# Transformer forward pass with causal attention, quantised linear layer and local attention

A Trainium2 kernel in raw Bass, and a series of changes to it. Each change is traced through the code, then its result is given.

A `Fori` loop runs over two batch elements, and the work is cut into stages such as `project`, `attend`, `linear` and `local_attention`. Each stage is a `Block` in which every engine has its own instruction stream, and the semaphores that `Stage` hands out by name are what orders them. In `attend`, TensorE computes masked scores in a first pass, VectorE takes row maxima and splits them into three bf16 rows, and DMAs place those rows in partitions 96 to 98 of the query stack. A second pass computes the scores with keys on partitions and the maxima included, ScalarE exponentiates them into the two-slot buffer `probs`, and `pv` multiplies by values that carry a column of ones for the denominators. `local_attention` instead normalises its probabilities in `pr` before they are transposed, using reciprocals of the sums that ScalarE accumulates.

## The inputs

The reference program's inputs, by name, type and shape:

~~~text
L0_attn_x: float32 [2, 2048, 256]
L0_attn_Wq: float32 [256, 256]
L0_attn_Wk: float32 [256, 256]
L0_attn_Wv: float32 [256, 256]
L0_attn_Wo: float32 [256, 256]
L0_ffn_weight: float32 [256, 256]
L0_ffn_bias: float32 [256]
L0_ffn_delta_w: float32 [256, 8]
L0_ffn_delta_act: float32 [1]
L1_attn_Wq_down: float32 [256, 1024]
L1_attn_Wk_down: float32 [256, 1024]
L1_attn_Wv_down: float32 [256, 1024]
L1_attn_Wq_up_c: float32 [64, 8]
L1_attn_Wq_up_e: float32 [64, 8]
L1_attn_Wk_up_c: float32 [64, 8]
L1_attn_Wk_up_e: float32 [64, 8]
L1_attn_Wv_up: float32 [64, 16]
L1_attn_Wc: float32 [256, 256]
L1_ffn_wqkv: float32 [2, 256, 1536]
L1_ffn_q_scale: float32 [2, 64]
L1_ffn_k_scale: float32 [2, 64]
L1_ffn_wo: float32 [2, 512, 256]
L1_ffn_ln_g: float32 [2, 256]
L1_ffn_ln_b: float32 [2, 256]
L1_ffn_w1: float32 [2, 256, 1364]
L1_ffn_b1: float32 [2, 1364]
L1_ffn_w2: float32 [2, 682, 256]
L1_ffn_b2: float32 [2, 256]
~~~

## The kernel

This version passes the check below. Parts that the changes do not touch are left out, as marked.

~~~python
from contextlib import ExitStack
import numpy as np
import concourse.bass as bass
from concourse import mybir
F32 = mybir.dt.float32
BF16 = mybir.dt.bfloat16
I32 = mybir.dt.int32
ALU = mybir.AluOpType
ACT = mybir.ActivationFunctionType
AX = mybir.AxisListType
B, T, C = 2, 2048, 256
P = 128
NT = T // P
KT = C // P
CH = 512
NCH = T // CH
TPC = CH // P
NEG = -1e30
EPS = 1e-5
H, D = 16, 16
GH = 4
NG = H // GH
VW = D + 1
PARTS = 3
Q_PART = [0, 0, 1, 0, 1, 2]
K_PART = [0, 1, 0, 2, 1, 0]
NS = len(Q_PART)
KS = NS * D
LAT = 64
BLK = 32
NB = C // BLK
TINY = 1e-30
EXPONENT = 0x7F800000
FP4_MAX = 6.0
ROUND = 1.5 * 2.0 ** 23 * 0.5
DEPTH, LH, LD = 2, 8, 64
INNER = LH * LD
NP = LH // 2
HID = 682
NHT = -(-HID // P)
HLAST = HID - (NHT - 1) * P
ITEMS = [(g, c) for g in range(NG) for c in (range(NCH) if g % 2 == 0 else reversed(range(NCH)))]
STEPS = [(n, g, c, kt) for n, (g, c) in enumerate(ITEMS) for kt in range(TPC * (c + 1))]
ITEM_END = {s: n for s, (n, g, c, kt) in enumerate(STEPS) if kt == TPC * (c + 1) - 1}
TURN_LAG = 2
ROWS_LAG = 4
RATE = 1.0
def first_pass_slots():
    slots = []
    for n, (g, c) in enumerate(ITEMS):
        own = []
        for j in range(GH):
            own += [(n, (j, 1, i, cc)) for i in range(TPC) for cc in range(c)]
            own += [(n, (j, heads, i, c)) for i, heads in enumerate((4, 2, 1, 1)) if j % heads == 0]
        slots += own[:TURN_LAG] + ([(n - 1, "maxima")] if n else []) + own[TURN_LAG:]
    slots.append((len(ITEMS) - 1, "maxima"))
    fixed = 128
    cost = [fixed + (CH if what == "maxima" or what[3] < ITEMS[n][1] else what[1] * (what[2] + 1) * P)
            for n, what in slots]
    work = [GH * (fixed + CH - max(0, kt - TPC * c) * P) for n, g, c, kt in STEPS]
    slots_to, work_to = np.cumsum(cost), np.concatenate([[0], np.cumsum(work)])
    due = {}
    for n in range(len(ITEMS)):
        first = next(s for s, step in enumerate(STEPS) if step[0] == n)
        due[max(0, first - ROWS_LAG)] = slots.index((n, "maxima")) + 1
    plan, taken = [], 0
    for s in range(len(STEPS) + 1):
# ... lines 68 to 74 left out
SLOTS, SLOTS_TO = first_pass_slots()
LAST_SLOT = {n: m for m, (n, what) in enumerate(SLOTS) if len(what) == 4}
def steps_slots(s):
    return list(range(SLOTS_TO[s + 1], SLOTS_TO[s + 2]))
class Stage:
    def __init__(self, nc, pool, names):
        self.nc = nc
        names = names.split()
        while len(pool) < len(names):
            pool.append(nc.alloc_semaphore(f"stage_sem{len(pool)}"))
        self.by_name = dict(zip(names, pool))
    def __getitem__(self, name):
        return self.by_name[name]
# ... lines 88 to 91 left out
def scratch(k, ctx):
    def sb(name, shape, dt=F32):
        k["names"].append(name)
        n = k["names"].count(name)
        return ctx.enter_context(k["nc"].sbuf_tensor(name if n == 1 else f"{name}_{n}", shape, dt))
    return sb
def program(nc, a, out):
    pool = []
    ps = nc.alloc_psum_tensor("banks", [P, 8, CH], F32)
    x = nc.alloc_sbuf_tensor("x_tok", [P, NT + 1, C], F32)
    identf = nc.alloc_sbuf_tensor("identf", [P, P], F32)
    identb = nc.alloc_sbuf_tensor("identb", [P, P], BF16)
    mask_qk = nc.alloc_sbuf_tensor("mask_qk", [P, P], BF16)
    mask_kq = nc.alloc_sbuf_tensor("mask_kq", [P, P], BF16)
    wqk1 = nc.alloc_sbuf_tensor("wqk1", [P, KT, NG, P], F32)
    wrot1 = nc.alloc_sbuf_tensor("wrot1", [P, KT, NG, P], F32)
    wv1 = nc.alloc_sbuf_tensor("wv1", [P, KT, C], F32)
    wq_lin = nc.alloc_sbuf_tensor("wq_lin", [P, KT, C], F32)
    act_factor = nc.alloc_sbuf_tensor("act_factor", [P, 1], F32)
# ... lines 111 to 114 left out
    with nc.Fori(0, B) as b:
# ... lines 116 to 119 left out
        with nc.sbuf_tensor("x_mid", [P, NT + 1, C], F32) as x2, nc.sbuf_tensor("x_kept", [P, NT, C], F32) as keep:
# ... lines 121 to 125 left out
def prepare(k):
    nc, a, ps, x = k["nc"], k["a"], k["ps"], k["x"]
    identf = k["identf"]
    S = Stage(nc, k["pool"], "consts wdown wup wlin zeroed masks wT wT_out fold built folded copied q chain wlT tan")
    NL = H * LAT // P
    with ExitStack() as ctx:
# ... lines 132 to 140 left out
        Q = [sb(f"qw{i}", [P, KT * C]) for i in range(3)]
        small = [sb(f"qs{i}", [P, KT * NB]) for i in range(3)]
        KINDS = [(0, 0, "wqk1", 0), (1, 1, "wqk1", 1), (0, 3, "wrot1", 0), (1, 4, "wrot1", 1), (2, 2, "wv1", 0)]
        NTR = 3 * NL
        with nc.Block() as block:
# ... lines 146 to 167 left out
            def _(pool):
                pool.memset(x[:, 0, :], 0.0).then_inc(S["zeroed"], 1)
                pool.memset(upbd[:, :, :], 0.0).then_inc(S["zeroed"], 1)
            @block.scalar
            def _(act):
                act.wait_ge(S["wlin"], 64)
                act.activation(small[0][:, :], dl[:, :], ACT.Tanh, scale=4.0).then_inc(S["tan"], 1)
                act.activation(da[:, :], da[:, :], ACT.Tanh, scale=4.0).then_inc(S["tan"], 1)
                act.wait_ge(S["tan"], 2)
                act.activation(dl[:, :], small[0][:, :], ACT.Exp, scale=0.5 * float(np.log(2.0))).then_inc(S["tan"], 1)
                act.activation(k["act_factor"][:, :], da[:, :], ACT.Exp, scale=0.5 * float(np.log(2.0)))\
                    .then_inc(S["tan"], 1)
                for n in range(NTR):
                    act.wait_ge(S["wT"], n + 1)
                    act.copy(wdT[:, n // NL, n % NL, :], ps[:, n % 4, 0:C]).then_inc(S["wT_out"], 1)
            @block.vector
            def _(dve):
                dve.wait_ge(S["consts"], 48)
                dve.tensor_copy(k["identb"][:, :], identf[:, :]).then_inc(S["masks"], 1)
                dve.tensor_copy(k["mask_qk"][:, :], masks[:, 0, :]).then_inc(S["masks"], 1)
                dve.tensor_copy(k["mask_kq"][:, :], masks[:, 1, :]).then_inc(S["masks"], 1)
                dve.wait_ge(S["wup"], 160)
                dve.wait_ge(S["zeroed"], 2)
                for half in range(2):
# ... lines 192 to 194 left out
                    for i in range(2):
                        src = up[r, i, D // 2:D].rearrange("p (n two) -> p n two", two=2)
                        dst = upbd[r, 3 + i, c0 + D // 2:c0 + D].rearrange("p (n two) -> p n two", two=2)
                        dve.tensor_scalar(dst[:, :, 0], src[:, :, 1], -1.0, None, ALU.mult).then_inc(S["built"], 1)
                        dve.tensor_copy(dst[:, :, 1], src[:, :, 0]).then_inc(S["built"], 1)
                dve.wait_ge(S["wlin"], 64)
# ... lines 201 to 244 left out
QUANT_STEPS = 12
def quantise(dve, done, src, n, big, small, factor, pointer, base=0):
    v = [q[:, :].rearrange("p (n e) -> p n e", e=BLK) for q in big]
    top, scale, inverse = (s[:, :] for s in small)
# ... lines 249 to 253 left out
    def wide(s):
        return s.rearrange("p (n o) -> p n o", o=1).to_broadcast([P, n, BLK])
# ... lines 256 to 284 left out
def project(k, b, layer, xT, parts, values, stacks):
    nc, a, ps, x, identf = k["nc"], k["a"], k["ps"], k["x"], k["identf"]
    S = Stage(nc, k["pool"], "x_in w_in tables ones mm ev_act ev_dve v t high rest mid low stacked")
    rot = layer == 1
    NX, NV, NQ = 2 * NCH, NT // 2, NG * NCH
# ... lines 290 to 303 left out
    with ExitStack() as ctx:
# ... lines 305 to 314 left out
        with nc.Block() as block:
            @block.sync
            def _(sp):
                if not rot:
                    for c in range(NCH):
                        sp.dma_start(x[:, 1 + c * TPC:1 + (c + 1) * TPC, :],
                                     a["L0_attn_x"][b].rearrange("(n p) c -> p n c", p=P)[:, c * TPC:(c + 1) * TPC, :])\
                            .then_inc(S["x_in"], 16)
                    for t in range(KT):
                        for i, n in enumerate("qk"):
                            sp.dma_start(wqk[:, t, :, i * 64:i * 64 + 64],
                                         a[f"L0_attn_W{n}"][t * P:(t + 1) * P, :].rearrange("p (g n) -> p g n", g=NG))\
                                .then_inc(S["w_in"], 16)
                    sp.dma_start(wv[:, :, :], a["L0_attn_Wv"].rearrange("(t p) n -> p t n", p=P)).then_inc(S["w_in"], 16)
                else:
                    sp.dma_start(tab[:, :, :], a["c_rope"].rearrange("t p n -> p t n")).then_inc(S["tables"], 16)
                for part in ("high", "mid", "low"):
                    sp.wait_ge(S[part], NCH)
                for j in range(GH):
                    load_stack(sp, parts, stacks, 0, j, S["stacked"])
                sp.wait_ge(S["stacked"], 16 * 2 * NS * GH)
            @block.tensor
            def _(pe):
# ... lines 338 to 345 left out
                if not rot:
                    pe.wait_ge(S["w_in"], 16 * 5)
                for n in range(NX, len(jobs)):
                    kind, at = jobs[n]
# ... lines 350 to 377 left out
            def _(act):
                def empty(kind):
                    for n in by_act:
                        if jobs[n][0] == kind:
                            empty_bank(act, act.copy, n).then_inc(S["ev_act"], 1)
                empty("x")
                for what, u in turns:
                    if what == "values":
                        empty("v")
                    if what == "take":
                        act.wait_ge(*v_ready(u))
                        act.copy(parts[:, u // NCH, 0, (u % NCH) * CH:(u % NCH + 1) * CH], vbuf[:, u % 2, :])\
                            .then_inc(S["high"], 1)
                    if what == "split":
                        m = u
                        act.wait_ge(S["rest"], m + 1)
                        act.copy(parts[:, m // NCH, 1, (m % NCH) * CH:(m % NCH + 1) * CH], rbuf[:, m % 2, :])\
                            .then_inc(S["mid"], 1)
            @block.vector
            def _(dve):
# ... lines 398 to 406 left out
                for what, u in turns:
                    if what == "values":
                        empty("v")
                    if what == "take":
                        c = u % NCH
                        if rot:
                            for r in range(2):
# ... lines 414 to 417 left out
                                dve.tensor_tensor(prod[:, u % 2, r, :], ps[:, n % 8, :], tab[:, r, c * CH:(c + 1) * CH],
                                                  ALU.mult).then_inc(S["ev_dve"], 1)
                        else:
                            n = place["qk", u]
# ... lines 422 to 438 left out
            def _(pool):
                pool.memset(values[:, :, :, D:VW], 1.0).then_inc(S["ones"], 1)
                pool.wait_ge(S["ones"], 1)
                pool.memset(stacks[1][KS:KS + PARTS, :, :, :], 1.0).then_inc(S["ones"], 1)
                pool.wait_ge(S["ones"], 2)
                for what, u in turns:
                    if rot and what == "take":
                        pool.wait_ge(*emptied(place["qk", 2 * u + 1]))
                        if u >= 2:
                            pool.wait_ge(S["high"], u - 1)
                            pool.wait_ge(S["rest"], u - 1)
                        pool.tensor_tensor(vbuf[:, u % 2, :], prod[:, u % 2, 0, :], prod[:, u % 2, 1, :], ALU.add)\
                            .then_inc(S["v"], 1)
                    if what == "split":
                        m = u
                        pool.wait_ge(S["rest"], m + 1)
                        pool.wait_ge(S["mid"], m + 1)
                        cols = slice((m % NCH) * CH, (m % NCH + 1) * CH)
                        pool.tensor_tensor(parts[:, m // NCH, 2, cols], rbuf[:, m % 2, :], parts[:, m // NCH, 1, cols],
                                           ALU.subtract).then_inc(S["low"], 1)
    S.end()
def attend(k, parts, values, o, stacks, wo, wo_in):
    nc, ps = k["nc"], k["ps"]
    identf, identb = k["identf"], k["identb"]
    S = Stage(nc, k["pool"], " ".join(f"stack{g}" for g in range(1, NG)) + " "
              + " ".join(f"rows{n}" for n in range(len(ITEMS)))
              + " ones_rows scored bank_read max_out max_split scores_kq exped pv_done cleared o_out values_in recip w_in")
    SCORE, PV, FIRST_PASS, NFP = 0, 4, 5, 3
    with ExitStack() as ctx:
        sb = scratch(k, ctx)
        stacks = [stacks, (sb("stack_q", [P, NCH, GH, CH], BF16), sb("stack_k", [P, NCH, GH, CH], BF16))]
        probs = sb("probs", [P, 2, GH, CH])
        vcur = sb("values_group", [P, 2, NT, GH, VW])
        osb = sb("o_dims", [P, CH])
        chunk_max = sb("chunk_max", [P, 2, GH, TPC, NCH])
        neg_max = sb("neg_max", [P, 2, GH * TPC])
        mT = sb("max_rows_f", [GH * TPC, 2, P])
        mrow = sb("max_rows", [GH * TPC, 2, PARTS, P], BF16)
        rden = sb("rden", [P, TPC * GH])
        with nc.Block() as block:
            @block.sync
            def _(sp):
                sp.dma_start(wo[:, :, :], wo_in.rearrange("(t p) n -> p t n", p=P)).then_inc(S["w_in"], 16)
                for n, (g, c) in enumerate(ITEMS):
                    sp.wait_ge(S["max_split"], 4 * (n + 1))
                    for i in range(PARTS):
                        sp.dma_start(stacks[g % 2][0][KS + i:KS + i + 1, c, :, :], mrow[:, n % 2, i, :])\
                            .then_inc(S[f"rows{n}"], 16)
                    turn = n % NCH - (g > 0)
                    if g + 1 < NG and 0 <= turn < 2:
                        if g:
                            sp.wait_ge(S["bank_read"], SLOTS.index((NCH * g - 1, "outputs")) + 1)
                        for j in range(GH // 2):
                            load_stack(sp, parts, stacks[(g + 1) % 2], g + 1, turn * GH // 2 + j, S[f"stack{g + 1}"])
                sp.wait_ge(S["w_in"], 16)
            @block.gpsimd
            def _(pool):
                pool.memset(stacks[1][1][KS:KS + PARTS, :, :, :], 1.0).then_inc(S["ones_rows"], 1)
            @block.tensor
            def _(pe):
                pe.sem_inc(S["pv_done"], 2)
                def first_pass(m):
                    n, what = SLOTS[m]
                    g, c = ITEMS[n]
                    if m >= NFP:
                        pe.wait_ge(S["bank_read"], m - NFP + 1)
                    bank = ps[:, FIRST_PASS + m % NFP, :]
                    if what == "outputs":
                        pe.wait_ge(S["o_out"], n + 1)
                        for i in range(TPC):
                            ins = pe.transpose(bank[:, i * P:(i + 1) * P], osb[:, i * P:(i + 1) * P],
                                               identf[:, :])
                        ins.then_inc(S["scored"], 1)
                        return
                    if what == "maxima":
                        pe.wait_ge(S["max_out"], n + 1)
                        pe.transpose(bank[0:GH * TPC, 0:P], neg_max[:, n % 2, :], identf[:, :]).then_inc(S["scored"], 1)
                        return
                    j0, heads, i, cc = what
                    sq, sk = stacks[g % 2]
                    if g and n % NCH == 0:
                        pe.wait_ge(S[f"stack{g}"], 16 * 2 * NS * GH)
                    diag = cc == c
                    width = (i + 1) * P if diag else CH
                    for j in range(heads):
                        out = bank[:, j * width:(j + 1) * width]
                        ins = pe.matmul(out, sq[0:KS, c, j0 + j, i * P:(i + 1) * P], sk[0:KS, cc, j0 + j, 0:width],
                                        start=True, stop=not diag, skip_group_check=True)
                        if diag:
                            ins = pe.matmul(out[:, width - P:width], identb[:, :], k["mask_qk"][:, :], start=False,
                                            stop=True, skip_group_check=True)
                    ins.then_inc(S["scored"], 1)
                def pv(s):
                    n, g, c, kt = STEPS[s]
                    if n % NCH == kt == 0:
                        pe.wait_ge(S["values_in"], g + 1)
                    if kt == 0:
                        if n == 0:
                            pe.wait_ge(S["cleared"], 1)
                        pe.wait_ge(S["o_out"], n)
                    pe.wait_ge(S["exped"], 2 * s + 4)
                    off = max(0, kt - TPC * c) * P
                    for j in range(GH):
                        ins = pe.matmul(ps[32 * j:32 * j + VW, PV, off:CH], vcur[:, g % 2, kt, j, :],
                                        probs[:, s % 2, j, off:CH], start=(kt == 0), stop=(s in ITEM_END),
                                        skip_group_check=True)
                    ins.then_inc(S["pv_done"], 1)
                for m in steps_slots(-1):
                    first_pass(m)
                for s, (n, g, c, kt) in enumerate(STEPS):
                    sq, sk = stacks[g % 2]
                    off = max(0, kt - TPC * c) * P
                    diag = kt >= TPC * c
                    slots = steps_slots(s)
                    at = [len(slots) * i // 4 for i in range(5)]
                    if kt == 0:
                        pe.wait_ge(S[f"rows{n}"], 16 * PARTS)
                        if g:
                            pe.wait_ge(S["ones_rows"], 1)
                    for j in range(GH):
                        if j == 2:
                            for m in slots[at[0]:at[1]]:
                                first_pass(m)
                        if j % 2 == 0:
                            pe.wait_ge(S["exped"], 2 * s + j // 2 + 1)
                        keys = sk[0:KS + PARTS, kt // TPC, j, (kt % TPC) * P:(kt % TPC + 1) * P]
                        ins = pe.matmul(ps[:, SCORE + j, off:CH], keys,
                                        sq[0:KS + PARTS, c, j, off:CH], start=True, stop=not diag,
                                        skip_group_check=True)
                        if diag:
                            ins = pe.matmul(ps[:, SCORE + j, off:off + P], identb[:, :], k["mask_kq"][:, :],
                                            start=False, stop=True, skip_group_check=True)
                        if j % 2:
                            ins.then_inc(S["scores_kq"], 1)
                    for m in slots[at[1]:at[3]]:
                        first_pass(m)
                    if s:
                        pv(s - 1)
                    for m in slots[at[3]:]:
                        first_pass(m)
                pv(len(STEPS) - 1)
                for m in steps_slots(len(STEPS)):
                    first_pass(m)
            @block.scalar
            def _(act):
                act.sem_inc(S["exped"], 2)
                def take(n, s):
                    act.wait_ge(S["pv_done"], s + 3)
                    if n:
                        act.wait_ge(S["scored"], SLOTS.index((n - 1, "outputs")) + 1)
                    act.copy(osb[:, :], ps[:, PV, :]).then_inc(S["o_out"], 1)
                for s, (n, g, c, kt) in enumerate(STEPS):
                    off = max(0, kt - TPC * c) * P
                    for half in range(2):
                        act.wait_ge(S["scores_kq"], 2 * s + half + 1)
                        if half == 0:
                            act.wait_ge(S["pv_done"], s + 1)
                        act.activation(probs[:, s % 2, 2 * half:2 * half + 2, off:CH],
                                       ps[:, SCORE + 2 * half:SCORE + 2 * half + 2, off:CH], ACT.Exp)\
                            .then_inc(S["exped"], 1)
                    if s - 1 in ITEM_END:
                        take(ITEM_END[s - 1], s - 1)
                take(len(ITEMS) - 1, len(STEPS) - 1)
            @block.vector
            def _(dve):
                dve.memset(ps[:, PV, :], 0.0).then_inc(S["cleared"], 1)
                def values_of(g):
                    if g >= 2:
                        dve.wait_ge(S["pv_done"], len(STEPS) // NG * (g - 1) + 2)
                    dve.tensor_copy(vcur[:, g % 2, :, :, :], values[:, :, g * GH:(g + 1) * GH, :])\
                        .then_inc(S["values_in"], 1)
                def read_bank(m):
                    n, what = SLOTS[m]
                    g, c = ITEMS[n]
                    dve.wait_ge(S["scored"], m + 1)
                    bank = ps[:, FIRST_PASS + m % NFP, :]
                    if what == "maxima":
# ... lines 616 to 621 left out
                    if n >= 2:
                        dve.wait_ge(S["max_out"], n - 1)
                    width = (i + 1) * P if cc == c else CH
                    dve.tensor_reduce(chunk_max[:, n % 2, j:j + heads, i, cc],
                                      bank[:, 0:heads * width].rearrange("p (h n) -> p h n", h=heads), AX.X,
                                      ALU.max).then_inc(S["bank_read"], 1)
                    if m == LAST_SLOT[n]:
                        dve.wait_ge(S["bank_read"], m + 1)
                        dve.tensor_reduce(neg_max[:, n % 2, :], chunk_max[:, n % 2, :, :, 0:c + 1]
                                          .rearrange("p h i c -> p (h i) c"), AX.X, ALU.max,
                                          negate=True).then_inc(S["max_out"], 1)
                def split_maxima(n, bank):
                    f, b = mT, mrow[:, n % 2, :, :]
                    steps = ((b[:, 0, :], f[:, 0, :], None), (f[:, 1, :], f[:, 0, :], b[:, 0, :]),
                             (b[:, 1, :], f[:, 1, :], None), (b[:, 2, :], f[:, 1, :], b[:, 1, :]))
                    dve.wait_ge(S["max_split"], 4 * n)
                    dve.tensor_copy(f[:, 0, :], bank[0:GH * TPC, 0:P]).then_inc(S["bank_read"], 1)
                    dve.wait_ge(S["bank_read"], SLOTS.index((n, "maxima")) + 1)
                    if n >= 2:
                        dve.wait_ge(S[f"rows{n - 2}"], 16 * PARTS)
                    for i, (dst, a, less) in enumerate(steps):
                        dve.wait_ge(S["max_split"], 4 * n + i)
                        if less is None:
                            dve.tensor_copy(dst, a).then_inc(S["max_split"], 1)
                        else:
                            dve.tensor_tensor(dst, a, less, ALU.subtract).then_inc(S["max_split"], 1)
                def normalise(n, bank):
                    g, c = ITEMS[n]
                    if n:
                        dve.wait_ge(S["bank_read"], SLOTS.index((n - 1, "outputs")) + 1)
                    v = bank.rearrange("p (i j d) -> p i j d", i=TPC, j=GH)
                    r = rden[:, :].rearrange("p (i j o) -> p i j o", i=TPC, j=GH)
                    dve.reciprocal(r, v[:, :, :, D:VW]).then_inc(S["recip"], 1)
                    dve.wait_ge(S["recip"], n + 1)
                    dve.tensor_tensor(o[:, c * TPC:(c + 1) * TPC, g * GH * D:(g + 1) * GH * D]
                                      .rearrange("p i (j d) -> p i j d", j=GH),
                                      v[:, :, :, 0:D], r.to_broadcast([P, TPC, GH, D]), ALU.mult)\
                        .then_inc(S["bank_read"], 1)
                values_of(0)
                for m in steps_slots(-1):
# ... lines 662 to 679 left out
def project_out(k, wo, o):
    nc, ps, x, identf = k["nc"], k["ps"], k["x"], k["identf"]
    S = Stage(nc, k["pool"], "turned o_T y summed stats aggr var root rstd shift out act_out")
    SLOT, AHEAD = 4, 2
# ... lines 684 to 689 left out
            def _(pe):
                for t in range(NT + AHEAD):
                    if t < NT:
                        if t >= SLOT:
                            pe.wait_ge(S["o_T"], t - SLOT + 1)
                        for i in range(KT):
                            ins = pe.transpose(ps[:, t % SLOT, i * P:(i + 1) * P], o[:, t, i * P:(i + 1) * P],
                                               identf[:, :])
                        ins.then_inc(S["turned"], 1)
                    if t >= AHEAD:
                        m = t - AHEAD
                        pe.wait_ge(S["o_T"], m + 1)
                        if m >= SLOT:
                            pe.wait_ge(S["summed"], m - SLOT + 1)
                        for i in range(KT):
                            ins = pe.matmul(ps[:, SLOT + m % SLOT, 0:C], oT[:, m % SLOT, i, :], wo[:, i, :],
                                            start=(i == 0), stop=(i == KT - 1))
                        ins.then_inc(S["y"], 1)
            @block.scalar
            def _(act):
                for t in range(NT):
                    act.wait_ge(S["turned"], t + 1)
                    if t >= SLOT:
                        act.wait_ge(S["y"], t - SLOT + 1)
                    act.copy(oT[:, t % SLOT, :, :], ps[:, t % SLOT, 0:C].rearrange("p (t n) -> p t n", t=KT))\
                        .then_inc(S["o_T"], 1)
                    if t >= 2 * TPC and t % TPC == 0:
                        norm_root(act, S, tiles, t // TPC - 2)
                    if t >= 2 * TPC and t % TPC == 3:
                        norm_chunk_act(act, S, x, tiles, t // TPC - 2)
                for c in range(NCH - 2, NCH):
                    norm_root(act, S, tiles, c)
                    norm_chunk_act(act, S, x, tiles, c)
            @block.vector
            def _(dve):
                for t in range(NT + 1):
                    if t < NT:
                        dve.wait_ge(S["y"], t + 1)
                        dve.tensor_tensor(x[:, 1 + t, :], ps[:, SLOT + t % SLOT, 0:C], x[:, 1 + t, :], ALU.add)\
                            .then_inc(S["summed"], 1)
                    if t:
                        layer_norm_stats(dve, S, x[:, t, :], tiles, t - 1, (S["summed"], t))
                        if t % TPC == 0:
                            norm_variance(dve, S, tiles, t // TPC - 1)
                    if t > TPC and t % TPC == 3:
                        norm_chunk(dve, S, x, tiles, t // TPC - 1)
                norm_chunk(dve, S, x, tiles, NCH - 1)
    S.end()
BY_ACT = 2
def norm_scratch(sb):
    return sb("stats", [P, NT, 6]), sb("mv", [P, NT, 2]), sb("std", [P, NT]), sb("rstd", [P, NT]), sb("shift", [P, NT])
# ... lines 741 to 745 left out
def norm_chunk(dve, S, x, tiles, c):
# ... lines 747 to 751 left out
    dve.scalar_tensor_tensor(out=shift[:, own], in0=mv[:, own, 0], scalar=-1.0, in1=rstd[:, own], op0=ALU.mult,
                             op1=ALU.mult).then_inc(S["shift"], 1)
    for t in range(c * TPC + BY_ACT, (c + 1) * TPC):
        dve.tensor_scalar(x[:, 1 + t, :], x[:, 1 + t, :], mv[:, t, 0:1], rstd[:, t:t + 1], ALU.subtract, ALU.mult)\
# ... lines 756 to 766 left out
def linear(k):
    nc, a, ps, x, identf = k["nc"], k["a"], k["ps"], k["x"], k["identf"]
    S = Stage(nc, k["pool"], "bias_in quantised biased turned xq_T y summed stats aggr var root rstd shift out "
# ... lines 770 to 781 left out
            def _(sp):
                sp.dma_start(bias[:, :], a["L0_ffn_bias"].rearrange("(o d) -> o d", o=1).to_broadcast([P, C]))\
                    .then_inc(S["bias_in"], 16)
            @block.gpsimd
            def _(pool):
                pool.wait_ge(S["bias_in"], 16)
                for c in range(NCH):
                    pool.wait_ge(S["quantised"], QUANT_STEPS * (c + 1))
                    xc = x[:, 1 + c * TPC:1 + (c + 1) * TPC, :]
                    pool.tensor_tensor(xc, xc, bias[:, :].rearrange("p (o n) -> p o n", o=1).to_broadcast([P, TPC, C]),
                                       ALU.add).then_inc(S["biased"], 1)
# ... lines 793 to 814 left out
            def _(act):
                for n in range(KT * NCH):
                    c, t = n // KT, n % KT
                    if c >= 2 and t == 0:
                        norm_root(act, S, tiles, c - 2)
                    act.wait_ge(S["turned"], n + 1)
                    if c >= 2:
                        act.wait_ge(S["y"], TPC * (c - 1))
                    act.copy(xqT[:, c % 2, t, :], ps[:, (c % 2) * KT + t, :]).then_inc(S["xq_T"], 1)
                    if c >= 2 and t == KT - 1:
                        norm_chunk_act(act, S, x, tiles, c - 2)
                for c in range(NCH - 2, NCH):
                    norm_root(act, S, tiles, c)
                    norm_chunk_act(act, S, x, tiles, c)
# ... lines 829 to 854 left out
def local_attention(k, l, x2):
    nc, a, ps, x, identf, identb = k["nc"], k["a"], k["ps"], k["x"], k["identf"], k["identb"]
    S = Stage(nc, k["pool"], "w_q w_k w_v w_o tables0 tables1 scales tab_ready zero_k masks h0 h1 h_T h_T_out qk_q qk_k v_mm v_out "
              "sq_q sq_k rot_q rot_k sumsq sum_q sum_k inv_n qn kn q_T k_T q_T_out k_T_out scored maxed exped rinv pn "
              "p_T p_T_out pv o_T_out y x_out clamp")
    BH, BQ, BK, BV, BO, BS, BT = 0, 1, 2, 3, 4, 5, 7
    SLOT = 4
    EARLY = 2
    PAIRS = NP * NT
    PROJECTED = ((0, 1), (), (2,), ())
    with ExitStack() as ctx:
# ... lines 866 to 885 left out
        with nc.Block() as block:
# ... lines 887 to 910 left out
            def _(pe):
# ... lines 912 to 935 left out
                def scores(n):
                    w, p = n // NP, n % NP
                    if p == 0:
                        pe.wait_ge(S["q_T_out"], w + 1)
                        pe.wait_ge(S["k_T_out"], 2 * (w + 1))
                    pe.wait_ge(S["exped"], n + 1)
                    s0, s1 = order(w)
                    pe.matmul(ps[:, BS + n % 2, :].rearrange("p (a b n) -> p a b n", a=2, b=2), qT[:, p, :],
                              kbd[:, p, :, s0:s1 + 1:s1 - s0, :], start=True, stop=False, skip_group_check=True)
                    m = lmask[:, 0 if w == 0 else 1 if w % SLOT == 0 else 2]
                    pe.matmul(ps[:, BS + n % 2, :], identb[:, :], m.rearrange("p a b n -> p (a b n)"),
                              start=False, stop=True, skip_group_check=True).then_inc(S["scored"], 1)
                def turn_p(n):
                    pe.wait_ge(S["pn"], n + 1)
                    pe.wait_ge(S["p_T_out"], n)
                    for i in range(4):
# ... lines 952 to 1006 left out
            def _(act):
                act.sem_inc(S["exped"], 2)
                for i in range(4):
                    w = a["L1_ffn_q_scale" if i < 2 else "L1_ffn_k_scale"]
                    for half in range(2):
                        s = (half + i) % 2
                        act.dma_start(hscale[:, i, half * 32:half * 32 + 32],
                                      w[bass.ds(l, 1), s * 32:s * 32 + 32].to_broadcast([P, 32])).then_inc(S["scales"], 16)
                def h_out(w):
                    act.wait_ge(S["h_T"], w + 3)
# ... lines 1017 to 1036 left out
                def exp(n):
                    act.wait_ge(S["maxed"], n + 1)
                    act.wait_ge(S["p_T"], n + 1)
                    for h in range(2):
                        ins = act.activation(pr[:, n % 2, h, :], ps[:, BS + n % 2, h * 2 * P:(h + 1) * 2 * P],
                                             ACT.Exp, bias=nmax[:, n % 2, h:h + 1], accum_out=rsum[:, n % 2, h:h + 1])
                    ins.then_inc(S["exped"], 1)
                def p_out(n):
                    act.wait_ge(S["p_T"], n + 3)
                    act.copy(pT[:, n % 2, :], ps[:, BT, :]).then_inc(S["p_T_out"], 1)
                def o_out(w):
                    act.wait_ge(S["pv"], w + 1)
                    act.copy(oT[:, :, :], ps[:, BO, :].rearrange("p (n m) -> p n m", n=NP)).then_inc(S["o_T_out"], 1)
# ... lines 1050 to 1075 left out
            def _(pool):
                pool.memset(x2[:, 0, :], 0.0).then_inc(S["masks"], 1)
                pool.memset(mhalf[:, :], -0.5).then_inc(S["masks"], 1)
                pool.memset(kbd[:, :, :, :, :], 0.0).then_inc(S["zero_k"], 1)
                pool.memset(v[:, SLOT - 1, :], 0.0).then_inc(S["zero_k"], 1)
                pool.wait_ge(S["masks"], 5)
                for w in range(NT):
                    for i, rotated in enumerate(("rot_q", "rot_k")):
                        own = slice(i * LH, (i + 1) * LH)
                        pool.wait_ge(S["clamp"], 2 * w + i + 1)
                        pool.tensor_tensor(inv_n[:, own], ssum[:, own], mhalf[:, own], ALU.pow).then_inc(S["inv_n"], 1)
                        pool.wait_ge(S[rotated], w + 1)
                        pool.tensor_tensor(pc[:, i, :], pc[:, i, :], psn[:, i, :], ALU.add).then_inc(S["sumsq"], 1)
            @block.vector
            def _(dve):
# ... lines 1091 to 1109 left out
                QK = ((BQ, "sq_q", "sum_q", "rot_q"), (BK, "sq_k", "sum_k", "rot_k"))
                def squares(w, i):
# ... lines 1112 to 1117 left out
                    dve.wait_ge(S[sum_], w + 1)
                    dve.tensor_scalar(ssum[:, own], ssum[:, own], 1e-24, None, ALU.max).then_inc(S["clamp"], 1)
                def rotate(w, i):
                    bank, squared, _, done = QK[i]
# ... lines 1122 to 1125 left out
                    def table(j, lo, hi):
                        return tab[:, 2 * i + j, w:w + 1, lo:hi].to_broadcast([P, LH, hi - lo])
                    dve.tensor_tensor(pc[:, i, :].rearrange("p (h d) -> p h d", h=LH), src, table(0, 0, LD), ALU.mult)
                    for lo, hi in ((0, 32), (32, 64)):
                        ins = dve.tensor_tensor(dst[:, :, lo:hi], src[:, :, 32 - lo:64 - lo], table(1, lo, hi), ALU.mult)
                    ins.then_inc(S[done], 1)
                def normalise(w):
                    dve.wait_ge(S["k_T"], w)
                    for i, (dst, done) in enumerate(((qn, "qn"), (kn, "kn"))):
                        dve.wait_ge(S["inv_n"], 2 * w + i + 1)
                        dve.wait_ge(S["sumsq"], 2 * w + i + 1)
                        r3 = inv_n[:, i * LH:(i + 1) * LH].rearrange("p (h o) -> p h o", o=1).to_broadcast([P, LH, LD])
                        dve.tensor_tensor(dst[:, :].rearrange("p (h d) -> p h d", h=LH),
                                          pc[:, i, :].rearrange("p (h d) -> p h d", h=LH), r3, ALU.mult)\
                            .then_inc(S[done], 1)
                def maximum(n):
                    dve.wait_ge(S["scored"], n + 1)
                    dve.tensor_reduce(nmax[:, n % 2, :], ps[:, BS + n % 2, :].rearrange("p (h n) -> p h n", h=2),
                                      AX.X, ALU.max, negate=True).then_inc(S["maxed"], 1)
                def scale(n):
                    dve.wait_ge(S["exped"], n + 3)
                    dve.wait_ge(S["pn"], n)
                    dve.reciprocal(rinv[:, n % 2, :], rsum[:, n % 2, :]).then_inc(S["rinv"], 1)
                    dve.wait_ge(S["rinv"], n + 1)
                    for h in range(2):
                        ins = dve.tensor_scalar(pr[:, n % 2, h, :], pr[:, n % 2, h, :], rinv[:, n % 2, h:h + 1], None,
                                                ALU.mult)
                    ins.then_inc(S["pn"], 1)
                def add(w):
                    dve.wait_ge(S["y"], w + 1)
                    dve.tensor_tensor(x2[:, w + 1, :], ps[:, BH, C:2 * C], x[:, w + 1, :],
                                      ALU.add).then_inc(S["x_out"], 1)
                for i in range(2):
                    squares(0, i)
                make_tables(0, 0, EARLY)
                for i in range(2):
                    rotate(0, i)
                normalise(0)
                make_tables(1, EARLY, NT)
                for n in range(PAIRS):
                    w, p = n // NP, n % NP
                    ahead = w + 1 < NT
                    if p == 1 and ahead:
                        squares(w + 1, 1)
                    maximum(n)
                    if p == 1 and ahead:
# ... lines 1172 to 1182 left out
def feed_forward(k, l, x2):
    nc, a, ps, x, identf = k["nc"], k["a"], k["ps"], k["x"], k["identf"]
    S = Stage(nc, k["pool"], "w2_in w1_0 w1_1 w_zero small_in h_in stats mv var rstd normed turned h_T ag gelued hidden y x_sum x_out")
    BT, BA, BG, BY = 0, 2, 4, 6
    HP = NHT * P
    with ExitStack() as ctx:
# ... lines 1189 to 1204 left out
        with nc.Block() as block:
            @block.sync
            def _(sp):
                def load_weights():
# ... lines 1209 to 1211 left out
                    with nc.allow_non_contiguous_dma(reason="small vectors, one element to a partition"):
# ... lines 1213 to 1218 left out
                        for dst, n_ in ((lg, "L1_ffn_ln_g"), (lb, "L1_ffn_ln_b")):
                            sp.dma_start(dst[:, :], row(a[n_]).rearrange("o (t p) -> p (o t)", p=P)).then_inc(S["small_in"], 16)
                    sp.dma_start(b2[:, :], row(a["L1_ffn_b2"]).to_broadcast([P, C])).then_inc(S["small_in"], 16)
                    sp.dma_start(w2[:, 0:NHT - 1, :], a["L1_ffn_w2"][bass.ds(l, 1), 0:n, :]
                                 .rearrange("o (t p) n -> p (o t) n", p=P)).then_inc(S["w2_in"], 16)
# ... lines 1224 to 1314 left out
            def _(dve):
# ... lines 1316 to 1325 left out
                def normalise(c):
                    dve.wait_ge(S["rstd"], c + 1)
                    dve.wait_ge(S["turned"], KT * c)
                    for i in range(TPC):
                        dve.tensor_scalar(hn[:, i, :], hs[:, i, :], mv[:, i, 0:1], rstd[:, i:i + 1], ALU.subtract,
                                          ALU.mult).then_inc(S["normed"], 1)
                statistics(0)
                normalise(0)
                dve.wait_ge(S["small_in"], 16 * 7)
                def emit(dve, c, ahead):
                    for n in range(NHT):
                        dve.wait_ge(S["gelued"], NHT * c + n + 1)
                        dve.scalar_tensor_tensor(out=hid[:, n, :], in0=ps[:, BA + n % 2, :], scalar=b1[:, 0, n:n + 1],
                                                 in1=gl[:, n % 2, :], op0=ALU.add, op1=ALU.mult).then_inc(S["hidden"], 1)
                        if ahead and n == 0:
                            statistics(c + 1)
# ... lines 1342 to 1350 left out
def finish(k, b, keep):
    nc, x, out = k["nc"], k["x"], k["out"]
    S = Stage(nc, k["pool"], "summed pool_sum stats aggr var root rstd shift out act_out stored")
    BY_POOL = 3
# ... lines 1355 to 1359 left out
            def _(pool):
                for t in range(BY_POOL, NT, 2):
                    pool.tensor_tensor(x[:, 1 + t, :], x[:, 1 + t, :], keep[:, t, :], ALU.add)\
                        .then_inc(S["pool_sum"], 1)
# ... lines 1364 to 1384 left out
            def _(act):
                for c in range(NCH):
                    norm_root(act, S, tiles, c)
                    norm_chunk_act(act, S, x, tiles, c)
            @block.sync
            def _(sp):
                for c in range(NCH):
                    sp.wait_ge(S["out"], (TPC - BY_ACT) * (c + 1))
                    sp.wait_ge(S["act_out"], BY_ACT * (c + 1))
                    sp.dma_start(out[b].rearrange("(n p) c -> p n c", p=P)[:, c * TPC:(c + 1) * TPC, :],
                                 x[:, 1 + c * TPC:1 + (c + 1) * TPC, :]).then_inc(S["stored"], 16)
                sp.wait_ge(S["stored"], 16 * NCH)
    S.end()
def keep_input(k, keep):
    nc, x = k["nc"], k["x"]
    S = Stage(nc, k["pool"], "kept")
    with nc.Block() as block:
        @block.vector
        def _(dve):
            dve.tensor_copy(keep[:, 0:8, :], x[:, 1:9, :]).then_inc(S["kept"], 1)
        @block.scalar
        def _(act):
            act.copy(keep[:, 8:13, :], x[:, 9:14, :]).then_inc(S["kept"], 1)
        @block.gpsimd
        def _(pool):
            pool.tensor_copy(keep[:, 13:16, :], x[:, 14:17, :]).then_inc(S["kept"], 1)
    S.end()
def constants():
# ... lines 1413 to 1422 left out
    rows = np.tile(head.transpose(0, 2, 1), (1, 2 * GH, 1))
# ... lines 1424 to 1435 left out
def kernel(**inputs):
# ... lines 1437 to 1440 left out
    for name, v in {**inputs, **constants()}.items():
        v = np.ascontiguousarray(v)
        arrays[f"in_{name}"] = v
        aps[name] = nc.dram_tensor(f"in_{name}", v.shape, mybir.dt.from_np(v.dtype), kind="ExternalInput").ap()
    out = nc.dram_tensor("out_x", (B, T, C), F32, kind="ExternalOutput").ap()
# ... lines 1446 to 1449 left out
~~~

## The check

Each version is built for the chip and then run in the instruction-level simulator with its race detector on. The run must end, and the outputs must be finite and agree with the reference within bounds. A version can fail by a data race (a PSUM bank conflict among them), a semaphore race, a deadlock, NaN or inf, wrong values, a read of memory that it has not written, or a refusal by the build. The simulator fills memory that was never written with NaN and refuses most reads of bytes that still belong to an earlier tile.

## Change 1, to the kernel above

~~~diff
--- before.py
+++ after.py
@@ -1147,10 +1147,9 @@
                     dve.wait_ge(S["pn"], n)
                     dve.reciprocal(rinv[:, n % 2, :], rsum[:, n % 2, :]).then_inc(S["rinv"], 1)
                     dve.wait_ge(S["rinv"], n + 1)
-                    for h in range(2):
-                        ins = dve.tensor_scalar(pr[:, n % 2, h, :], pr[:, n % 2, h, :], rinv[:, n % 2, h:h + 1], None,
-                                                ALU.mult)
-                    ins.then_inc(S["pn"], 1)
+                    dve.tensor_tensor(pr[:, n % 2, :, :], pr[:, n % 2, :, :],
+                                      rinv[:, n % 2, :].rearrange("p (h o) -> p h o", o=1).to_broadcast([P, 2, 2 * P]),
+                                      ALU.mult).then_inc(S["pn"], 1)
                 def add(w):
                     dve.wait_ge(S["y"], w + 1)
                     dve.tensor_tensor(x2[:, w + 1, :], ps[:, BH, C:2 * C], x[:, w + 1, :],
~~~

In `scale`, the two per-head `tensor_scalar` multiplies of `pr` by `rinv` become one `tensor_tensor` multiply against a broadcast view of `rinv`. Two things are to be checked: whether the broadcast view pairs each head's 2 * P columns of `pr` with that head's own reciprocal, and whether `pn` still rises once per `n`, only after both heads of `pr` are written.

`exp` fills `pr[:, n % 2, h, :]` from bank columns `h * 2 * P:(h + 1) * 2 * P`, so a slot holds two heads of 256 columns, and head h's sum goes to `rsum[:, n % 2, h:h + 1]`. `dve.reciprocal(rinv[:, n % 2, :], rsum[:, n % 2, :])` keeps that index. The new operand views the two reciprocals as [P, 2, 1] through `o=1` and repeats only the last axis 256 times. Element (p, h, column) of `pr` therefore meets `rinv[p, n % 2, h]` for every column. Output and first input name the same elements, and all operands start at partition 0.

One instruction now writes all 512 elements of the slot and carries the only `.then_inc(S["pn"], 1)`, so the increment follows both heads. One call of `scale` adds one, and `turn_p` still waits for `n + 1`. Ahead of the multiply, `exped` at `n + 3` is the initial 2 plus n + 1 calls of `exp`, and `dve.wait_ge(S["rinv"], n + 1)` separates the reciprocal from its reader on VectorE. The products and their order are kept.

Verdict: it passes the check.

Result: the version passed the check.

## Change 2, to the kernel above

~~~diff
--- before.py
+++ after.py
@@ -41,6 +41,7 @@
 HLAST = HID - (NHT - 1) * P
 ITEMS = [(g, c) for g in range(NG) for c in (range(NCH) if g % 2 == 0 else reversed(range(NCH)))]
 STEPS = [(n, g, c, kt) for n, (g, c) in enumerate(ITEMS) for kt in range(TPC * (c + 1))]
+DIAGONAL = [s for s, (n, g, c, kt) in enumerate(STEPS) if kt >= TPC * c]
 ITEM_END = {s: n for s, (n, g, c, kt) in enumerate(STEPS) if kt == TPC * (c + 1) - 1}
 TURN_LAG = 2
 ROWS_LAG = 4
@@ -462,7 +463,7 @@
     identf, identb = k["identf"], k["identb"]
     S = Stage(nc, k["pool"], " ".join(f"stack{g}" for g in range(1, NG)) + " "
               + " ".join(f"rows{n}" for n in range(len(ITEMS)))
-              + " ones_rows scored bank_read max_out max_split scores_kq exped pv_done cleared o_out values_in recip w_in")
+              + " causal ones_rows scored bank_read max_out max_split scores_kq exped pv_done cleared o_out values_in recip w_in")
     SCORE, PV, FIRST_PASS, NFP = 0, 4, 5, 3
     with ExitStack() as ctx:
         sb = scratch(k, ctx)
@@ -494,6 +495,14 @@
             @block.gpsimd
             def _(pool):
                 pool.memset(stacks[1][1][KS:KS + PARTS, :, :, :], 1.0).then_inc(S["ones_rows"], 1)
+                pool.wait_ge(S["ones_rows"], 1)
+                for i, s in enumerate(DIAGONAL):
+                    off = (STEPS[s][3] - TPC * STEPS[s][2]) * P
+                    pool.wait_ge(S["exped"], 2 * s + 4)
+                    pool.wait_ge(S["causal"], i)
+                    block = probs[:, s % 2, :, off:off + P]
+                    pool.affine_select(block, block, [[0, GH], [1, P]], ALU.is_ge, 0.0, base=0, channel_multiplier=-1)\
+                        .then_inc(S["causal"], 1)
             @block.tensor
             def _(pe):
                 pe.sem_inc(S["pv_done"], 2)
@@ -537,6 +546,8 @@
                             pe.wait_ge(S["cleared"], 1)
                         pe.wait_ge(S["o_out"], n)
                     pe.wait_ge(S["exped"], 2 * s + 4)
+                    if s in DIAGONAL:
+                        pe.wait_ge(S["causal"], DIAGONAL.index(s) + 1)
                     off = max(0, kt - TPC * c) * P
                     for j in range(GH):
                         ins = pe.matmul(ps[32 * j:32 * j + VW, PV, off:CH], vcur[:, g % 2, kt, j, :],
@@ -548,7 +559,6 @@
                 for s, (n, g, c, kt) in enumerate(STEPS):
                     sq, sk = stacks[g % 2]
                     off = max(0, kt - TPC * c) * P
-                    diag = kt >= TPC * c
                     slots = steps_slots(s)
                     at = [len(slots) * i // 4 for i in range(5)]
                     if kt == 0:
@@ -563,11 +573,8 @@
                             pe.wait_ge(S["exped"], 2 * s + j // 2 + 1)
                         keys = sk[0:KS + PARTS, kt // TPC, j, (kt % TPC) * P:(kt % TPC + 1) * P]
                         ins = pe.matmul(ps[:, SCORE + j, off:CH], keys,
-                                        sq[0:KS + PARTS, c, j, off:CH], start=True, stop=not diag,
+                                        sq[0:KS + PARTS, c, j, off:CH], start=True, stop=True,
                                         skip_group_check=True)
-                        if diag:
-                            ins = pe.matmul(ps[:, SCORE + j, off:off + P], identb[:, :], k["mask_kq"][:, :],
-                                            start=False, stop=True, skip_group_check=True)
                         if j % 2:
                             ins.then_inc(S["scores_kq"], 1)
                     for m in slots[at[1]:at[3]]:
~~~

The causal mask of the second-pass scores moves from a `mask_kq` matmul before the exponential to an `affine_select` on `probs` after it, counted by `causal`. Two things are to be checked: whether each select on `probs` is ordered after both exponentials of its step and before `pv` reads it, and whether the select overwrites exactly the later keys, whatever value the unmasked exponential left there.

ScalarE starts `exped` at 2 and adds two per step, so `pool.wait_ge(S["exped"], 2 * s + 4)` passes once both halves of step s are written. Select i then adds one to `causal`, and `pv(s)` waits for `DIAGONAL.index(s) + 1`, the count that this select brings. The slot's next writer is the exponential of step s + 2, which waits for `pv_done` at s + 3: the initial 2 plus `pv` of steps 0 to s. It therefore follows `pv(s)`, which follows the select. Apart from `ones_rows` and `causal`, which Pool itself raises and which keep its own instructions apart, the select needs only exponentials whose scores TensorE issues ahead of `pv(s)`, so no circle of waits forms.

In `probs` the partition is the key, since `keys` is the stationary operand, and the column is the query. The pattern `[[0, GH], [1, P]]` with `channel_multiplier=-1` gives query minus key in each of the four heads. `ALU.is_ge` keeps key <= query and fills 0.0 elsewhere. Columns from `off + P` on are queries later than every key of the tile. A later key's exponential may be huge; it is replaced, not multiplied, so `pv` reads zero.

Verdict: it passes the check.

Result: the version passed the check.

## Change 3, to the kernel above

~~~diff
--- before.py
+++ after.py
@@ -41,6 +41,7 @@
 HLAST = HID - (NHT - 1) * P
 ITEMS = [(g, c) for g in range(NG) for c in (range(NCH) if g % 2 == 0 else reversed(range(NCH)))]
 STEPS = [(n, g, c, kt) for n, (g, c) in enumerate(ITEMS) for kt in range(TPC * (c + 1))]
+DIAGONAL = [s for s, (n, g, c, kt) in enumerate(STEPS) if kt >= TPC * c]
 ITEM_END = {s: n for s, (n, g, c, kt) in enumerate(STEPS) if kt == TPC * (c + 1) - 1}
 TURN_LAG = 2
 ROWS_LAG = 4
@@ -462,7 +463,7 @@
     identf, identb = k["identf"], k["identb"]
     S = Stage(nc, k["pool"], " ".join(f"stack{g}" for g in range(1, NG)) + " "
               + " ".join(f"rows{n}" for n in range(len(ITEMS)))
-              + " ones_rows scored bank_read max_out max_split scores_kq exped pv_done cleared o_out values_in recip w_in")
+              + " causal ones_rows scored bank_read max_out max_split scores_kq exped pv_done cleared o_out values_in recip w_in")
     SCORE, PV, FIRST_PASS, NFP = 0, 4, 5, 3
     with ExitStack() as ctx:
         sb = scratch(k, ctx)
@@ -563,11 +564,8 @@
                             pe.wait_ge(S["exped"], 2 * s + j // 2 + 1)
                         keys = sk[0:KS + PARTS, kt // TPC, j, (kt % TPC) * P:(kt % TPC + 1) * P]
                         ins = pe.matmul(ps[:, SCORE + j, off:CH], keys,
-                                        sq[0:KS + PARTS, c, j, off:CH], start=True, stop=not diag,
+                                        sq[0:KS + PARTS, c, j, off:CH], start=True, stop=True,
                                         skip_group_check=True)
-                        if diag:
-                            ins = pe.matmul(ps[:, SCORE + j, off:off + P], identb[:, :], k["mask_kq"][:, :],
-                                            start=False, stop=True, skip_group_check=True)
                         if j % 2:
                             ins.then_inc(S["scores_kq"], 1)
                     for m in slots[at[1]:at[3]]:
~~~

The `mask_kq` matmul on diagonal score blocks is removed, the key-query matmul now always stops its group, and a `DIAGONAL` list and a `causal` semaphore are declared. Two things are to be checked: whether `probs` holds zero for every key later than its query when `pv` reads it, and whether each exponential stays finite against maxima that `first_pass` takes over scores masked by `mask_qk`.

Keys are the stationary operand, so a diagonal block of `probs` has 128 keys on partitions and 128 queries in columns `off:off + P`. The only term that pushed later keys down before `ACT.Exp` was the deleted matmul with `k["mask_kq"]`. The diff declares `DIAGONAL` and `causal` but adds no instruction that uses them. ScalarE therefore exponentiates unmasked scores, and `pv` multiplies every row of `probs[:, s % 2, j, off:CH]` by `vcur`. A query at position r of its tile gathers 127 - r later keys, so 127 of each 128 queries are affected. The `VW` ones column sums the same extra weights, so the denominator that `normalise` inverts is wrong too.

`first_pass` still adds `mask_qk` before the maxima are taken, so each maximum covers permitted keys only. A later key may score above it, and its exponent then exceeds 0, with a weight above 1. Whether one overflows depends on the data, but finite weights already spoil the result: the attention is no longer causal, and the output has wrong values.

Verdict: it gives wrong values.

Result: the version gave wrong values.

~~~text
output 0 (2, 2048, 256): relative error 6.436e-01 (under 2e-2 is asked for); farthest at (0, 36, 76): 2.5918936729431152 for -2.7179548740386963
~~~
